# A change to a kernel

A Trainium2 kernel in raw Bass. Each change is traced through the code before it is run; then its result is given, and at the end why.

## The inputs

The reference program's inputs, by name, type and shape:

~~~text
r_dense_features: float32 [2048, 128]
ids: int32 [2048, 26]
tbl_0: float32 [12500, 128]
tbl_1: float32 [12500, 128]
tbl_2: float32 [1250, 128]
tbl_3: float32 [125000, 128]
tbl_4: float32 [1000, 128]
tbl_5: float32 [1000, 128]
tbl_6: float32 [1000, 128]
tbl_7: float32 [1250, 128]
tbl_8: float32 [1000, 128]
tbl_9: float32 [1000, 128]
tbl_10: float32 [1000, 128]
tbl_11: float32 [1000, 128]
tbl_12: float32 [1250, 128]
tbl_13: float32 [12500, 128]
tbl_14: float32 [1000, 128]
tbl_15: float32 [1250, 128]
tbl_16: float32 [1000, 128]
tbl_17: float32 [1250, 128]
tbl_18: float32 [1000, 128]
tbl_19: float32 [1000, 128]
tbl_20: float32 [12500, 128]
tbl_21: float32 [1000, 128]
tbl_22: float32 [12500, 128]
tbl_23: float32 [1250, 128]
tbl_24: float32 [12500, 128]
tbl_25: float32 [1250, 128]
W_top1: float32 [479, 512]
b_top1: float32 [512]
W_top2: float32 [512, 256]
b_top2: float32 [256]
W_top3: float32 [256, 1]
~~~

## The kernel

This version passes the check below. Lines that stand in the diff are not repeated here, as marked.

~~~python
from contextlib import ExitStack
import concourse.bass as bass
from concourse import mybir
F32 = mybir.dt.float32
F32R = mybir.dt.float32r
U32 = mybir.dt.uint32
I32 = mybir.dt.int32
ACT = mybir.ActivationFunctionType
ALU = mybir.AluOpType
P = 128
NT = 26
# ... lines 12 to 19 stand in the diff
TPP = 2
CW = TPP * P
STEPS = 8
H = STEPS // TPP
GQ = TPP * Q // STEPS
TG = 4
NK = (NF - 1) // 2
ROW = NF - 1
KT = 3
# ... lines 29 to 43 stand in the diff
    sizes = [n // parts + (j < n % parts) for j in range(parts)]
# ... lines 45 to 88 stand in the diff
            ("weigh", u), ("mlp3", u)]
def dlrm_tower(nc, dense, dense_cols, ids, ids_rows, ids_rows_extra, gathered, picked, w1_pairs, w1_dense, b1, w2, b2, w3, z_dram,
               out):
    B, D = dense.shape
    TILES = B // P
    NP = TILES // TPP
    N1 = w1_dense.shape[1]
    N2 = w2.shape[1]
    M1 = N1 // P
    M2 = N2 // P
    V = picked[0].shape[0]
    VC = 8
# ... lines 101 to 126 stand in the diff
        def psum(name, shape):
            return ctx.enter_context(nc.psum_tensor(name, shape, F32))
        def sem(name):
            return ctx.enter_context(nc.semaphore(name))
        ident = sb("ident", [P, P])
        idx = sb("idx", [P, TILES, NT], U32)
        x = sb("x", [P, XR, TG, D])
        with nc.sbuf_tensor("arrived", [P, OH + EXTRA, TD], F32) as arrived:
            pass
        table_lo = sb("table_lo", [P, OH, TD], F32R)
        w1_lo = sb("w1_lo", [P, KT + 1, N1], F32R)
        zt_lo = sb("zt_lo", [P, KT + 1, CW], F32R)
        table_hi = sb("table_hi", [P, OH, TD], F32R)
        w1_hi = sb("w1_hi", [P, KT + 1, N1], F32R)
# ... lines 141 to 147 stand in the diff
        w2_sb = sb("w2_sb", [P, M1, N2])
        w3_sb = sb("w3_sb", [P, M2])
        b1_sb = sb("b1_sb", [P, M1])
        b2_sb = sb("b2_sb", [P, M2])
        h12 = sb("h12", [P, M1 + M2, CW])
        h2w = sb("h2w", [P, CW])
        ones = sb("ones", [P, 1])
        y_sb = sb("y_sb", [1, 2, CW])
# ... lines 156 to 166 stand in the diff
            ks = slice(half * (KT + 1) // 2, (half + 1) * (KT + 1) // 2)
            high.append(w1_hi[0:VP, ks].rearrange("p k n -> p (k n)"))
            low.append(w1_lo[0:VP, ks].rearrange("p k n -> p (k n)"))
        high.append(zt_hi[0:VP].rearrange("p k n -> p (k n)"))
# ... lines 171 to 182 stand in the diff
        row_id_ready = sem("row_id_ready")
        raw_loaded = [sem(f"raw_loaded{i}") for i in range(OH + EXTRA)]
        high_ready = sem("high_ready")
        low_ready = sem("low_ready")
        w1_loaded = sem("w1_loaded")
# ... lines 188 to 194 stand in the diff
        dense_moved = sem("dense_moved")
# ... lines 196 to 216 stand in the diff
            def load_table(k):
                for first, end in LOADS:
                    sp.dma_start(raws[k][first:end], picked[k].rearrange("(p c) d -> p (c d)", c=VC)[first:end])\
                        .then_inc(raw_loaded[k], 16)
            def store_z(t):
                sp.wait_ge(dots_moved[0], (t + 1) * (H // 2))
                sp.wait_ge(dots_moved[1], (t + 1) * (H // 2))
                if t >= 2:
                    sp.wait_ge(zt_loaded[t % 2], (t // 2) * 16 * (KT + 1))
                for s in range(S):
                    sp.dma_start(zd[t % 2, 0:NF * ROW, s].rearrange("(f g) q -> f g q", f=NF),
                                 zs[NF * s:NF * s + NF, t % 2, s % PLANES, 0:ROW, :])\
                        .then_inc(z_stored[t % 2], 16)
# ... lines 230 to 240 stand in the diff
                    n = min(FPK, ROW - FPK * k)
                    first = FPK * k * NF + 1
                    rows = lines[first:first + n * NF].rearrange("(f g) b -> f g b", f=n)[:, 0:NK]
                    sp.dma_start(zt[u][0:n * NK, k, tl * P:(tl + 1) * P], rows).then_inc(zt_loaded[tl], 16)
                n = ROW - FPK * (KT - 1)
# ... lines 246 to 252 stand in the diff
            sp.dma_start(w2_sb[:], w2.rearrange("(k p) n -> p k n", p=P)).then_inc(weights_loaded, 16)
            with nc.allow_non_contiguous_dma(reason="a few hundred words, once"):
# ... lines 255 to 261 stand in the diff
                u, tl = divmod(t, TPP)
                store_z(t)
                if tl == 0 and u >= 2:
                    store_y(u - 2)
                load_z(t)
            store_z(TILES - 2)
            store_y(NP - 3)
            load_z(TILES - 2)
            store_z(TILES - 1)
            load_z(TILES - 1)
            store_y(NP - 2)
            store_y(NP - 1)
            for stored in y_stored:
                sp.wait_ge(stored, NP // 2 * 16)
        @block.gpsimd
        def _(pool):
            nc.gpsimd.iota(row_id[:], pattern=[[1, VC]], base=0, channel_multiplier=VC,
                           allow_small_or_imprecise_dtypes=True).then_inc(row_id_ready, 1)
            nc.gpsimd.memset(ident[:], 0.0).then_inc(ident_zeroed, 1)
            nc.gpsimd.memset(ones[:], 1.0).then_inc(ones_ready, 1)
            pool.wait_ge(ident_zeroed, 1)
            nc.gpsimd.affine_select(out=ident[:], in_=ident[:], compare_op=ALU.not_equal, fill=1.0, base=0,
                                    pattern=[[-1, P]], channel_multiplier=1).then_inc(ident_ready, 1)
# ... lines 285 to 291 stand in the diff
                    pool.indirect_dma_start(
                        x[:, n % XR, i, :], None, table,
                        bass.IndirectOffsetOnAxis(ap=idx[:, v * TPP + tl, f:f + 1], axis=0))\
# ... lines 295 to 328 stand in the diff
                    pe.wait_ge(dots_moved[k % 2], u * H + k // 2)
                for q in range(GQ):
                    four = xt[:, u % 2, (k * GQ + q) * S:(k * GQ + q + 1) * S, :].rearrange("p s f -> p (s f)")
                    mm = nc.tensor.matmul(ps_g[0:S * NF, k % 2, q, 0:S * NF], four, four, start=True, stop=True)
                mm.then_inc(dots_ready, 1)
            def mlp1(u):
                pe.wait_ge(zt_ready, u + 1)
                if u == 0:
# ... lines 337 to 345 stand in the diff
                        cols = zt_hl[u][z][0:rows, k, :]
                        if k < KT:
                            cols = cols.rearrange("p (t s q) -> p s t q", t=TPP, s=S)
# ... lines 349 to 372 stand in the diff
        @block.scalar
        def _(act):
            def load_dense(v):
                if v >= DN:
                    act.wait_ge(zt_ready, v - DN + 1)
                act.dma_start(dn[:, v % DN, :], dense_cols[v]).then_inc(dense_loaded[v % DN], 16)
            def load_ids_b(v, h):
                ks = slice(*OH_HALVES[h])
# ... lines 381 to 412 stand in the diff
                t = u * TPP + tl
                if g == 0 and t >= 2:
                    act.wait_ge(z_stored[t % 2], (t // 2) * 16 * S)
                for s, first, end in PIECES:
                    rows = slice(first, end)
                    last = nc.scalar.copy(zs[rows, t % 2, s % PLANES, :, g * GQ:(g + 1) * GQ],
                                          ps_g[rows, k % 2, :, s * NF:(s + 1) * NF].rearrange("p q g -> p g q"))
                last.then_inc(dots_moved[0], 1)
            def move_w1():
                act.wait_ge(w1_loaded, 32)
                nc.scalar.copy(w1_hi[0:KP, 0:KT, :], w1_raw[0:KP, 0:KT, :]).then_inc(w1_high_ready, 1)
                nc.scalar.copy(w1_hi[:, KT, :], w1_raw[:, KT, :]).then_inc(w1_high_ready, 1)
            def move_mlp1(u):
# ... lines 426 to 477 stand in the diff
            def move_dots(u, k):
                dve.wait_ge(dots_ready, u * STEPS + k + 1)
                tl, g = divmod(k, H)
                t = u * TPP + tl
                if g == 1 and t >= 2:
                    dve.wait_ge(z_stored[t % 2], (t // 2) * 16 * S)
                for s, first, end in PIECES:
                    rows = slice(first, end)
                    last = nc.vector.tensor_copy(zs[rows, t % 2, s % PLANES, :, g * GQ:(g + 1) * GQ],
                                                 ps_g[rows, k % 2, :, s * NF:(s + 1) * NF]
                                                 .rearrange("p q g -> p g q"))
                last.then_inc(dots_moved[1], 1)
            def split_w1():
                dve.wait_ge(w1_high_ready, 1)
                nc.vector.tensor_tensor(out=w1_lo[0:KP, 0:KT, :], in0=w1_raw[0:KP, 0:KT, :],
                                        in1=w1_hi[0:KP, 0:KT, :].bitcast(F32), op=ALU.subtract).then_inc(w1_ready, 1)
                dve.wait_ge(w1_high_ready, 2)
                nc.vector.tensor_tensor(out=w1_lo[:, KT, :], in0=w1_raw[:, KT, :],
                                        in1=w1_hi[:, KT, :].bitcast(F32), op=ALU.subtract).then_inc(w1_ready, 1)
# ... lines 497 to 503 stand in the diff
                    dve.wait_ge(loaded, (u + 1) * (16 * (KT + 1)))
                nc.vector.tensor_copy(hi[0:KP, 0:KT, :], zt[u][0:KP, 0:KT, :]).then_inc(zt_high_ready, 1)
                dve.wait_ge(zt_high_ready, 2 * u + 1)
                nc.vector.tensor_tensor(out=lo[:, KT, :], in0=dn[:, u % DN, :], in1=hi[:, KT, :].bitcast(F32),
                                        op=ALU.subtract)
                dve.wait_ge(zt_high_ready, 2 * u + 2)
                nc.vector.tensor_tensor(out=lo[0:KP, 0:KT, :], in0=zt[u][0:KP, 0:KT, :],
# ... lines 511 to 530 stand in the diff
                    serve[work[0]](*work[1:])
def kernel(**inputs):
    import numpy as _np
    import concourse.bacc as _bacc
    from concourse import mybir as _mybir
    from concourse.bass_utils import run_bass_kernel_spmd as _run
    nc = _bacc.Bacc("TRN2", target_bir_lowering=False, num_devices=1, dynamic_dma_scratch_size=8192)
    ids = _np.asarray(inputs["ids"])
    dense = _np.asarray(inputs["r_dense_features"])
    w1 = _np.asarray(inputs["W_top1"])
    B = ids.shape[0]
    tiles = B // P
    pairs = tiles // TPP
    rows = [inputs[f"tbl_{f}"].shape[0] for f in range(NT)]
    smallest = [f for f in range(NT) if rows[f] == min(rows)]
    picked = smallest[-OH:]
    extra = smallest[-OH - EXTRA:-OH]
    gathered = [f for f in range(NT) if f not in picked + extra] + extra[::-1]
    feature = [0] + [1 + t for t in gathered + picked]
    row = {}
    for i in range(NF):
        for j in range(i + 1, NF):
            row[i, j] = row[j, i] = len(row) // 2
    pair_of = [(f, f + k) if f + k < ROW else (f + 1, f + k - ROW) for f in range(NF - 1) for k in range(1, NK + 1)]
    pair_of += [(NF - 1, k) for k in range(NF - 1 - NK, NF - 1)]
    order = _np.array([row[feature[f], feature[g]] for f, g in pair_of])
    given = {f"tbl_{f}": _np.asarray(inputs[f"tbl_{f}"]) for f in range(NT)}
    given.update({name: _np.asarray(inputs[name]) for name in ["b_top1", "W_top2", "b_top2", "W_top3"]})
    given["dense"] = dense
    given["ids"] = ids
    given["w1_pairs"] = w1[order]
    given["w1_dense"] = w1[len(row) // 2:]
    given["dense_cols"] = dense.reshape(Q, S, pairs, TPP, -1).transpose(2, 4, 1, 3, 0).reshape(pairs, -1, CW)
    given["ids_rows"] = ids[:, picked].reshape(P, pairs, TPP, OH).transpose(1, 3, 2, 0).reshape(pairs, OH, CW)
    given["ids_rows_extra"] = ids[:, extra].reshape(P, pairs, TPP, EXTRA).transpose(1, 3, 2, 0)[:EARLY]\
        .reshape(EARLY, EXTRA, CW)
    arrays, a = {}, {}
    for name, value in given.items():
        value = _np.ascontiguousarray(value)
        arrays[f"in_{name}"] = value
        a[name] = nc.dram_tensor(f"in_{name}", value.shape, _mybir.dt.from_np(value.dtype), kind="ExternalInput").ap()
    z = nc.dram_tensor("z_scratch", (NF * (ROW + 1) + 1, S, TPP * Q), _mybir.dt.float32, kind="Internal").ap()
    out = nc.dram_tensor("out_y", (B,), _mybir.dt.float32, kind="ExternalOutput").ap()
    dlrm_tower(nc, a["dense"], a["dense_cols"], a["ids"], a["ids_rows"], a["ids_rows_extra"], [(t, a[f"tbl_{t}"]) for t in gathered],
               [a[f"tbl_{t}"] for t in picked + extra], a["w1_pairs"], a["w1_dense"], a["b_top1"], a["W_top2"],
               a["b_top2"], a["W_top3"], z, out)
    r = _run(nc, [arrays], core_ids=[0])
    y = r.results[0]["out_y"].reshape(pairs, S, TPP, Q)
    return _np.ascontiguousarray(y.transpose(3, 1, 0, 2)).reshape(B, 1)
~~~

## The check

Each version is built for the chip and then run in the instruction-level simulator with its race detector on. The run must end, and the outputs must be finite and agree with the reference within bounds. A version can fail by a data race, a semaphore race, a deadlock, NaN or inf, wrong values, a read of memory that it has not written, or a refusal by the build. The simulator fills memory that was never written with NaN and refuses most reads of bytes that still belong to an earlier tile. The race detector takes semaphore waits and drains, with what follows from them, as order. Queue order serves between TensorE's matmuls and transposes, except in the row-tile case below; on another engine it does not order a compute instruction's write after an earlier compute instruction's read, whatever the distance. It also counts as data races, when nothing orders them, two engines on one PSUM bank and 32-partition quadrant, reads included; two matmuls from different row tiles of one tiling mode into one bank and quadrant; and two Pool instructions in which different Q7 cores both read or both write the same 16 partitions, the cores being counted from each operand's start partition. A wait on an engine's compute instruction covers its earlier compute instructions. Most reads of SBUF or PSUM bytes last written under another tensor's name are refused, padding included.

## Change 1, to the kernel above

~~~diff
--- before.py
+++ after.py
@@ -12,8 +12,7 @@
 NF = NT + 1
 OH = 9
 EXTRA = 3
-EXTRA_OF = [3, 3]
-EARLY = len(EXTRA_OF)
+EARLY = 2
 NX = NF - OH
 S = 4
 Q = P // S
@@ -29,15 +28,16 @@
 FPK = NF // KT
 KP = FPK * NK
 XR = 5
+TB = 4
 DN = 3
 PLANES = 2
 PIECES = [(0, 0, NF), (1, 0, 2 * NF), (2, 32, 64), (2, 64, 3 * NF), (3, 64, 4 * NF)]
 LOADS = [(0, 112), (112, 125)]
 OH_HALVES = [(0, -(-OH // 2)), (-(-OH // 2), OH)]
+JOBS = [(k, min(k + 2, OH)) for k in range(0, OH, 2)]
+EARLY_IDS = [(0, 2), (2, 4), (4, 7), (7, OH)]
 def extras(v):
-    return EXTRA_OF[v] if v < EARLY else 0
-def picks_of(v):
-    return list(range(OH, OH + extras(v))) + list(range(OH)) if v else list(range(OH + extras(v)))
+    return EXTRA if v < EARLY else 0
 def groups_of(v):
     n = NX - 1 - extras(v)
     parts = -(-n // TG)
@@ -45,44 +45,53 @@
     return [(1 + sum(sizes[:j]), sizes[j]) for j in range(parts)]
 def shared(n, steps, k):
     return range(n * k // steps, n * (k + 1) // steps)
+def turns_of(v):
+    return [("turn", v, tl, j) for tl in range(TPP) for j in range(len(groups_of(v)))]
 def first_features():
-    works = [("table", 0), ("table", 1), ("dense", 0)]
-    turns = [("turn", 0, tl, j) for tl in range(TPP) for j in range(len(groups_of(0)))]
-    picks = picks_of(0)
-    done = 0
-    for k in picks:
-        works.append(("pick", 0, k))
+    turns = turns_of(0) + turns_of(1)
+    works = [("table", 0), ("begin",), ("table", 1), ("dense", 0), ("both", 0), ("table", 2), ("dense", 1)]
+    for k in range(1, OH + EXTRA):
+        works += [("both", k), turns[k - 1]]
         if k + 2 < OH + EXTRA:
             works.append(("table", k + 2))
-        n = max(0, (k - 1) * len(turns) // (len(picks) - 2))
-        works += turns[done:n]
-        done = max(done, n)
-    return works + turns[done:]
-def phase(u, pairs):
+    works.append(("w1",))
+    return works, turns[OH + EXTRA - 1:]
+def phase(u, pairs, late):
     v = u + 1
-    more = v < pairs
+    more = EARLY <= v < pairs
     works = [("dense", v)] if more else []
-    picks = picks_of(v) if more else []
-    turns = [("turn", v, tl, j) for tl in range(TPP) for j in range(len(groups_of(v)))] if more else []
+    picks = [("pick", v, j) for j in range(len(JOBS))] if more else []
+    turns = turns_of(v) if more else []
+    slots = [[turns[n] for n in shared(len(turns), STEPS, k)] for k in range(STEPS)]
+    if u == 0:
+        for n, k in enumerate((0, 3, 6)):
+            slots[k].append(late[n])
+        late = late[3:]
+    elif u == 1:
+        for n, turn in enumerate(late):
+            slots[n].insert(0, turn)
+    elif v == pairs:
+        slots[1] += late[:1]
+        slots[2] += late[1:]
+    if v == pairs - 1:
+        late = slots[STEPS - 1]
+        slots[STEPS - 1] = []
     if u >= 2:
         works.append(("weigh", u - 2))
     for k in range(STEPS):
-        works += [("pick", v, picks[n]) for n in shared(len(picks), STEPS, k)]
+        works += [picks[n] for n in shared(len(picks), STEPS, k)]
         if k == 1 and u >= 2:
             works.append(("mlp3", u - 2))
         if k == H and u:
             works.append(("split", u - 1))
         if k == H + 2 and u and more:
             works.append(("mlp2", u - 1))
-        now = [turns[n] for n in shared(len(turns), STEPS, k)]
-        works += now[:1] + [("dots", u, k)] + now[1:]
+        works += slots[k][:1] + [("dots", u, k)] + slots[k][1:]
         if k == H + 1 and u and more:
             works.append(("mlp1", u - 1))
         if k == STEPS - 2 and u + 2 < pairs:
             works.append(("load_dense", u + 2))
-        if k == STEPS - 2 and not u:
-            works.append(("w1",))
-    return works
+    return works, late
 def last_perceptrons(pairs):
     u = pairs - 1
     return [("mlp1", u - 1), ("mlp2", u - 1), ("split", u), ("weigh", u - 1), ("mlp1", u), ("mlp3", u - 1), ("mlp2", u),
@@ -101,26 +110,47 @@
     VP = V // VC
     HALF = VC // 2
     TD = VC * D
+    PW = 4 * CW
     assert D == P and V == VP * VC and VP <= P and NF * NK == NF * (NF - 1) // 2
-    program = first_features()
+    program, late = first_features()
     for u in range(NP):
-        program += phase(u, NP)
+        works, late = phase(u, NP, late)
+        program += works
     program += last_perceptrons(NP)
-    inflow = [work for work in program if work[0] in ("pick", "turn")]
-    place = {work: n for n, work in enumerate(inflow)}
-    picks = [work for work in inflow if work[0] == "pick"]
-    pick_place = {work: n for n, work in enumerate(picks)}
+    inflow = [work for work in program if work[0] in ("both", "pick", "turn")]
+    layers = {"mlp1": M1, "mlp2": M2, "mlp3": 1}
+    made = []
+    for work in program:
+        if work[0] in layers:
+            made += [work + (m,) for m in range(layers[work[0]])]
+        elif work in inflow:
+            made.append(work)
+    place = {work: n for n, work in enumerate(made)}
     last_of = {}
-    for n, work in enumerate(inflow):
-        for tl in range(TPP):
-            if work[0] == "pick" or work[2] == tl:
-                last_of[work[1], tl] = n
+    for work in inflow:
+        pairs = range(EARLY) if work[0] == "both" else work[1:2]
+        for v in pairs:
+            for tl in range(TPP):
+                if work[0] != "turn" or work[2] == tl:
+                    last_of[v, tl] = place[work]
+    banks, room_after, used_by = {}, {}, [-1] * TB
+    for n, work in enumerate(made):
+        first = sum(len(taken) for taken in banks.values())
+        banks[work] = [(first + i) % TB for i in range(len(range(*JOBS[work[2]])) if work[0] == "pick" else 1)]
+        room_after[work] = max(used_by[bank] for bank in banks[work]) + 1
+        for bank in banks[work]:
+            used_by[bank] = n
+    portions = []
+    for work in inflow:
+        if work[0] != "turn":
+            wide = work[0] == "both" or len(range(*JOBS[work[2]])) == 2
+            n = PW // (2 * CW if wide else CW)
+            portions += [(work, c, n) for c in range(0, VC, n)]
+    portion_place = {portion[:2]: n for n, portion in enumerate(portions)}
+    inner = [sum(p[1] + p[2] < VC for p in portions[:n + 1]) for n in range(len(portions))]
     groups = [(v, tl, j) for v in range(NP) for tl in range(TPP) for j in range(len(groups_of(v)))]
     group_place = {group: n for n, group in enumerate(groups)}
     landed = [sum(groups_of(g[0])[g[2]][1] for g in groups[n % XR:n + 1:XR]) for n in range(len(groups))]
-    layers = [work + (m,) for work in program if work[0] in ("mlp1", "mlp2", "mlp3")
-              for m in range({"mlp1": M1, "mlp2": M2, "mlp3": 1}[work[0]])]
-    layer_place = {layer: n for n, layer in enumerate(layers)}
     with ExitStack() as ctx:
         def sb(name, shape, dt=F32):
             return ctx.enter_context(nc.sbuf_tensor(name, shape, dt))
@@ -141,7 +171,7 @@
         zt_hi = sb("zt_hi", [P, KT + 1, CW], F32R)
         row_id = sb("row_id", [P, VC])
         ids_b = sb("ids_b", [P, OH, CW], I32)
-        onehot = sb("onehot", [P, VC, CW], F32R)
+        onehot = sb("onehot", [P, 2, PW], F32R)
         xt = sb("xt", [P, 2, CW, NF])
         dn = sb("dn", [P, DN, CW])
         zs = sb("zs", [P, 2, PLANES, NF, Q])
@@ -156,11 +186,12 @@
         h1 = h12[:, 0:M1]
         h2 = h12[:, M1:M1 + M2]
         w1_hl = [w1_hi, w1_lo]
-        zt_hl = [(zt_hi, zt_lo)] * (NP - 1)
-        zt_hl.append([part[:, 0].rearrange("p (k n) -> p k n", n=CW) for part in (table_hi, table_lo)])
+        zt_hl = [(zt_hi, zt_lo)] * (NP - 2)
+        for k in range(2):
+            zt_hl.append([part[:, k].rearrange("p (k n) -> p k n", n=CW) for part in (table_hi, table_lo)])
         w1_raw = arrived[:, OH:OH + 2].rearrange("p t (k n) -> p (t k) n", n=N1)
-        zt = [arrived[:, OH + 2 if u < NP - 1 else 0].rearrange("p (k n) -> p k n", n=CW) for u in range(NP)]
-        assert (KT + 1) * N1 == 2 * TD and (KT + 1) * CW == TD and EARLY * EXTRA <= M1 + M2 and EXTRA == 3
+        zt = [arrived[:, OH + 2 if u < NP - 2 else u - (NP - 2)].rearrange("p (k n) -> p k n", n=CW) for u in range(NP)]
+        assert (KT + 1) * N1 == 2 * TD and (KT + 1) * CW == TD and EARLY * EXTRA == M1 + M2 and EXTRA == 3
         high = [table_hi[0:VP, k] for k in range(OH)]
         low = [table_lo[0:VP, k] for k in range(OH)]
         for half in range(2):
@@ -171,12 +202,18 @@
         low.append(zt_lo[0:VP].rearrange("p k n -> p (k n)"))
         tables = [(high[k], low[k]) for k in range(OH + EXTRA)]
         raws = [arrived[0:VP, k] for k in range(OH + EXTRA)]
-        ids_extra = [h12[:, EXTRA * v:EXTRA * (v + 1)].rearrange("p k n -> p (k n)").bitcast(I32) for v in range(EARLY)]
+        ids_rooms = [ids_b[:].rearrange("p k n -> p (k n)")[:, 4 * CW * i:4 * CW * (i + 1)] for i in range(2)]
+        ids_rooms += [room[:, 0:n * EARLY * CW].bitcast(I32) for room, n in
+                      ((zs[:, 0:2].rearrange("p i r g q -> p (i r g q)"), 3),
+                       (zs[:, 0:2].rearrange("p i r g q -> p (i r g q)")[:, 3 * EARLY * CW:], OH - 7),
+                       (h12[:].rearrange("p k n -> p (k n)"), EXTRA))]
+        early_ids = [room.rearrange("p (v k n) -> p v k n", v=EARLY, n=CW) for room in ids_rooms]
+        early_part = {k: (i, k - first) for i, (first, end) in enumerate(EARLY_IDS + [(OH, OH + EXTRA)])
+                      for k in range(first, end)}
         ZR = NF * ROW + 1
         zd = z_dram.rearrange("r s q -> (r s q)")[0:2 * ZR * P].rearrange("(i r s q) -> i r s q", i=2, s=S, q=Q)
-        ps_t = psum("ps_t", [P, 2, TG * P])
+        ps = psum("ps", [P, TB, TG * P])
         ps_g = psum("ps_g", [P, 2, GQ, P])
-        ps_m = psum("ps_m", [P, 2, 2 * CW])
         ident_zeroed = sem("ident_zeroed")
         ident_ready = sem("ident_ready")
         ones_ready = sem("ones_ready")
@@ -188,7 +225,7 @@
         w1_high_ready = sem("w1_high_ready")
         w1_ready = sem("w1_ready")
         weights_loaded = sem("weights_loaded")
-        ids_extra_loaded = sem("ids_extra_loaded")
+        early_ids_loaded = [sem(f"early_ids_loaded{i}") for i in range(len(EARLY_IDS) + 1)]
         ids_b_loaded = [sem(f"ids_b_loaded{i}") for i in range(2)]
         idx_loaded = sem("idx_loaded")
         dense_loaded = [sem(f"dense_loaded{i}") for i in range(DN)]
@@ -196,21 +233,19 @@
         x_loaded = [sem(f"x_loaded{i}") for i in range(XR)]
         onehot_made = sem("onehot_made")
         onehot_used = sem("onehot_used")
-        tp_ready = sem("tp_ready")
-        tp_moved = sem("tp_moved")
+        ps_ready = sem("ps_ready")
+        ps_moved = sem("ps_moved")
         dots_ready = sem("dots_ready")
         dots_moved = [sem(f"dots_moved{i}") for i in range(2)]
         z_stored = [sem(f"z_stored{i}") for i in range(2)]
         zt_loaded = [sem(f"zt_loaded{i}") for i in range(TPP)]
         zt_high_ready = sem("zt_high_ready")
         zt_ready = sem("zt_ready")
-        mlp_ready = sem("mlp_ready")
-        mlp_moved = sem("mlp_moved")
         h2w_begun = sem("h2w_begun")
         h2w_ready = sem("h2w_ready")
         y_stored = [sem(f"y_stored{i}") for i in range(2)]
         def bank_of_layer(u, layer, m):
-            return ps_m[:, layer_place[layer, u, m] % 2, 0:CW]
+            return ps[:, banks[layer, u, m][0], 0:CW]
         block = ctx.enter_context(nc.Block())
         @block.sync
         def _(sp):
@@ -230,11 +265,11 @@
             def load_z(t):
                 u, tl = divmod(t, TPP)
                 if u == 0 and tl == 0:
-                    sp.wait_ge(tp_ready, place["pick", EARLY - 1, OH + 2] + 1)
-                elif tl == 0 and u == NP - 1:
-                    sp.wait_ge(tp_ready, len(inflow))
-                elif tl == 0:
-                    sp.wait_ge(mlp_ready, layer_place["mlp1", u - 1, M1 - 1] + 1)
+                    sp.wait_ge(ps_ready, place["both", OH + 2] + 1)
+                elif tl == 0 and u == NP - 2:
+                    sp.wait_ge(ps_ready, place["pick", NP - 1, 0] + 1)
+                elif tl == 0 and u < NP - 2:
+                    sp.wait_ge(ps_ready, place["mlp1", u - 1, M1 - 1] + 1)
                 sp.wait_ge(z_stored[t % 2], (t // 2 + 1) * 16 * S)
                 lines = zd[t % 2].rearrange("r s q -> r (s q)")
                 for k in range(KT):
@@ -246,7 +281,7 @@
                 rows = lines[ROW * ROW + ROW - NK:ROW * ROW + ROW]
                 sp.dma_start(zt[u][n * NK:(n + 1) * NK, KT - 1, tl * P:(tl + 1) * P], rows).then_inc(zt_loaded[tl], 16)
             def store_y(u):
-                sp.wait_ge(mlp_moved, layer_place["mlp3", u, 0] + 1)
+                sp.wait_ge(ps_moved, place["mlp3", u, 0] + 1)
                 sp.dma_start(out[u * CW:(u + 1) * CW].rearrange("(o b) -> o b", o=1), y_sb[:, u % 2]).then_inc(y_stored[u % 2], 16)
             for k in range(OH + EXTRA):
                 load_table(k)
@@ -255,7 +290,7 @@
                 sp.dma_start(w3_sb[:], w3.rearrange("(k p) o -> p (k o)", p=P)).then_inc(weights_loaded, 16)
                 sp.dma_start(b1_sb[:], b1.rearrange("(k p) -> p k", p=P)).then_inc(weights_loaded, 16)
                 sp.dma_start(b2_sb[:], b2.rearrange("(k p) -> p k", p=P)).then_inc(weights_loaded, 16)
-            sp.wait_ge(tp_ready, max(place["pick", EARLY - 1, OH], place["pick", EARLY - 1, OH + 1]) + 1)
+            sp.wait_ge(ps_ready, place["both", OH + 1] + 1)
             sp.dma_start(w1_raw[0:KP, 0:KT], w1_pairs.rearrange("(k p) n -> p k n", k=KT)).then_inc(w1_loaded, 16)
             sp.dma_start(w1_raw[:, KT], w1_dense).then_inc(w1_loaded, 16)
             for t in range(TILES - TPP):
@@ -285,7 +320,7 @@
             pool.wait_ge(idx_loaded, 16)
             for n, (v, tl, j) in enumerate(groups):
                 if n >= XR:
-                    pool.wait_ge(tp_ready, place[("turn",) + groups[n - XR]] + 1)
+                    pool.wait_ge(ps_ready, place[("turn",) + groups[n - XR]] + 1)
                 first, count = groups_of(v)[j]
                 for i in range(count):
                     f, table = gathered[first - 1 + i]
@@ -295,34 +330,44 @@
                         .then_inc(x_loaded[n % XR], 16)
         @block.tensor
         def _(pe):
-            def pick(v, k):
-                n = place["pick", v, k]
-                pn = pick_place["pick", v, k]
-                if n >= 2:
-                    pe.wait_ge(tp_moved, n - 1)
-                if v == 0:
-                    pe.wait_ge(low_ready, k + 1)
-                for c in range(VC):
-                    if c % HALF == 0:
-                        pe.wait_ge(onehot_made, 2 * pn + c // HALF + 1)
-                    for part in (1, 0):
-                        mm = nc.tensor.matmul(ps_t[:, n % 2, 0:CW], tables[k][part][:, c * D:(c + 1) * D], onehot[0:VP, c, :],
-                                              start=(c == 0 and part == 1), stop=(c == VC - 1 and part == 0))
-                    if c == HALF - 1:
-                        mm.then_inc(onehot_used, 1)
-                mm.then_inc(tp_ready, 1)
+            def wait_for_room(*work):
+                if room_after[work] > 0:
+                    pe.wait_ge(ps_moved, room_after[work])
+            def portion_of(work, c, n):
+                at = portion_place[work, c]
+                ks = range(*JOBS[work[2]]) if work[0] == "pick" else [work[1]]
+                width = EARLY * CW if work[0] == "both" else CW
+                pe.wait_ge(onehot_made, at + 1)
+                for i in range(n):
+                    for m, k in enumerate(ks):
+                        first = (i * len(ks) + m) * width
+                        for part in (1, 0):
+                            mm = nc.tensor.matmul(ps[:, banks[work][m], 0:width],
+                                                  tables[k][part][:, (c + i) * D:(c + i + 1) * D],
+                                                  onehot[0:VP, at % 2, first:first + width],
+                                                  start=(c + i == 0 and part == 1),
+                                                  stop=(c + i == VC - 1 and part == 0))
+                mm.then_inc(*((onehot_used, 1) if c + n < VC else (ps_ready, 1)))
+            def both(k):
+                wait_for_room("both", k)
+                pe.wait_ge(low_ready, k + 1)
+                for c in range(0, VC, 2):
+                    portion_of(("both", k), c, 2)
+            def pick(v, j):
+                wait_for_room("pick", v, j)
+                size = PW // (CW * len(range(*JOBS[j])))
+                for c in range(0, VC, size):
+                    portion_of(("pick", v, j), c, size)
             def turn(v, tl, j):
-                n = place["turn", v, tl, j]
                 g = group_place[v, tl, j]
-                if n >= 2:
-                    pe.wait_ge(tp_moved, n - 1)
+                wait_for_room("turn", v, tl, j)
                 pe.wait_ge(x_loaded[g % XR], 16 * landed[g])
                 for i in range(groups_of(v)[j][1]):
-                    mm = nc.tensor.transpose(ps_t[:, n % 2, i * P:(i + 1) * P], x[:, g % XR, i, :], ident[:])
-                mm.then_inc(tp_ready, 1)
+                    mm = nc.tensor.transpose(ps[:, banks["turn", v, tl, j][0], i * P:(i + 1) * P], x[:, g % XR, i, :], ident[:])
+                mm.then_inc(ps_ready, 1)
             def dots(u, k):
                 if k % H == 0:
-                    pe.wait_ge(tp_moved, last_of[u, k // H] + 1)
+                    pe.wait_ge(ps_moved, last_of[u, k // H] + 1)
                 if k == 0:
                     pe.wait_ge(dense_moved, u + 1)
                 if u or k >= 2:
@@ -337,9 +382,7 @@
                     pe.wait_ge(w1_ready, 2)
                     pe.wait_ge(weights_loaded, 16 * 4)
                 for m in range(M1):
-                    n = layer_place["mlp1", u, m]
-                    if n >= 2:
-                        pe.wait_ge(mlp_moved, n - 1)
+                    wait_for_room("mlp1", u, m)
                     products = [(k, w, z) for k in range(KT + 1) for w, z in ((1, 0), (0, 1), (0, 0))]
                     for k, w, z in products:
                         rows = KP if k < KT else D
@@ -349,24 +392,24 @@
                         mm = nc.tensor.matmul(bank_of_layer(u, "mlp1", m), w1_hl[w][0:rows, k, m * P:(m + 1) * P],
                                               cols, start=((k, w, z) == products[0]),
                                               stop=((k, w, z) == products[-1]))
-                    mm.then_inc(mlp_ready, 1)
+                    mm.then_inc(ps_ready, 1)
             def mlp2(u):
                 for m in range(M2):
-                    pe.wait_ge(mlp_moved, layer_place["mlp2", u, m] - 1)
+                    wait_for_room("mlp2", u, m)
                     for k in range(M1):
                         if m == 0 and k == M1 - 1:
-                            pe.wait_ge(mlp_moved, layer_place["mlp1", u, M1 - 1] + 1)
+                            pe.wait_ge(ps_moved, place["mlp1", u, M1 - 1] + 1)
                         mm = nc.tensor.matmul(bank_of_layer(u, "mlp2", m), w2_sb[:, k, m * P:(m + 1) * P], h1[:, k, :],
                                               start=(k == 0), stop=(k == M1 - 1))
-                    mm.then_inc(mlp_ready, 1)
+                    mm.then_inc(ps_ready, 1)
             def mlp3(u):
                 pe.wait_ge(h2w_ready, u + 1)
-                pe.wait_ge(mlp_moved, layer_place["mlp3", u, 0] - 1)
+                wait_for_room("mlp3", u, 0)
                 mm = nc.tensor.matmul(bank_of_layer(u, "mlp3", 0)[0:1], ones[:], h2w[:], start=True, stop=True)
-                mm.then_inc(mlp_ready, 1)
+                mm.then_inc(ps_ready, 1)
             pe.wait_ge(ident_ready, 1)
             pe.wait_ge(ones_ready, 1)
-            serve = {"pick": pick, "turn": turn, "dots": dots, "mlp1": mlp1, "mlp2": mlp2, "mlp3": mlp3}
+            serve = {"both": both, "pick": pick, "turn": turn, "dots": dots, "mlp1": mlp1, "mlp2": mlp2, "mlp3": mlp3}
             for work in program:
                 if work[0] in serve:
                     serve[work[0]](*work[1:])
@@ -381,32 +424,50 @@
                 act.dma_start(ids_b[:, ks, :].rearrange("p k n -> p (k n)"),
                               ids_rows[v:v + 1, ks].rearrange("o k n -> o (k n)")
                               .to_broadcast([P, (ks.stop - ks.start) * CW])).then_inc(ids_b_loaded[h], 16)
-            def load_ids_extra(v):
-                act.dma_start(ids_extra[v], ids_rows_extra[v:v + 1].rearrange("o k n -> o (k n)")
-                              .to_broadcast([P, EXTRA * CW])).then_inc(ids_extra_loaded, 16)
+            def load_early_ids(i):
+                rows = ids_rows[0:EARLY, slice(*EARLY_IDS[i])] if i < len(EARLY_IDS) else ids_rows_extra
+                for v in range(EARLY):
+                    act.dma_start(early_ids[i][:, v].rearrange("p k n -> p (k n)"),
+                                  rows[v:v + 1].rearrange("o k n -> o (k n)").to_broadcast([P, rows.shape[1] * CW]))\
+                        .then_inc(early_ids_loaded[i], 16)
             def round_table(k):
                 act.wait_ge(raw_loaded[k], 16 * len(LOADS))
                 nc.scalar.copy(high[k], raws[k]).then_inc(high_ready, 1)
+            def round_next_table(k):
+                if k + 1 < OH + EXTRA:
+                    round_table(k + 1)
+                if k + 3 <= len(EARLY_IDS):
+                    load_early_ids(k + 3)
             def move_dense(v):
                 if v >= 2:
                     act.wait_ge(dots_ready, (v - 1) * STEPS)
                 act.wait_ge(dense_loaded[v % DN], 16 * (v // DN + 1))
                 nc.scalar.copy(xt[:, v % 2].rearrange("p (tq s) f -> p s tq f", s=S)[:, :, :, 0],
                                dn[:, v % DN, :].rearrange("p (s tq) -> p s tq", s=S)).then_inc(dense_moved, 1)
-            def move_pick(v, k):
-                n = place["pick", v, k]
-                act.wait_ge(tp_ready, n + 1)
+            def move_both(k):
+                n = place["both", k]
+                act.wait_ge(ps_ready, n + 1)
                 feature = NX + k if k < OH else NX - 1 - (k - OH)
-                nc.scalar.copy(xt[:, v % 2, :, feature], ps_t[:, n % 2, 0:CW]).then_inc(tp_moved, 1)
-                for h, (_, end) in enumerate(OH_HALVES):
-                    if k == end - 1 and v + 1 < NP:
+                nc.scalar.copy(xt[:].rearrange("p i b f -> p (i b) f")[:, :, feature], ps[:, banks["both", k][0], :]).then_inc(ps_moved, 1)
+                if k == EARLY_IDS[1][1] - 1:
+                    for h in range(len(OH_HALVES)):
+                        load_ids_b(EARLY, h)
+            def move_pick(v, j):
+                n = place["pick", v, j]
+                first, end = JOBS[j]
+                act.wait_ge(ps_ready, n + 1)
+                for m, k in enumerate(range(first, end)):
+                    last = nc.scalar.copy(xt[:, v % 2, :, NX + k], ps[:, banks["pick", v, j][m], 0:CW])
+                last.then_inc(ps_moved, 1)
+                for h, (_, stop) in enumerate(OH_HALVES):
+                    if first < stop <= end and v + 1 < NP:
                         load_ids_b(v + 1, h)
             def move_turn(v, tl, j):
                 n = place["turn", v, tl, j]
                 first, count = groups_of(v)[j]
-                act.wait_ge(tp_ready, n + 1)
+                act.wait_ge(ps_ready, n + 1)
                 nc.scalar.copy(xt[:, v % 2, tl * P:(tl + 1) * P, first:first + count],
-                               ps_t[:, n % 2, 0:count * P].rearrange("p (f b) -> p b f", f=count)).then_inc(tp_moved, 1)
+                               ps[:, banks["turn", v, tl, j][0], 0:count * P].rearrange("p (f b) -> p b f", f=count)).then_inc(ps_moved, 1)
             def move_dots(u, k):
                 act.wait_ge(dots_ready, u * STEPS + k + 1)
                 tl, g = divmod(k, H)
@@ -426,52 +487,66 @@
                 if u == 0:
                     act.wait_ge(weights_loaded, 16 * 4)
                 for m in range(M1):
-                    act.wait_ge(mlp_ready, layer_place["mlp1", u, m] + 1)
+                    act.wait_ge(ps_ready, place["mlp1", u, m] + 1)
                     nc.scalar.activation(h1[:, m, :], bank_of_layer(u, "mlp1", m), ACT.Relu,
-                                         bias=b1_sb[:, m:m + 1]).then_inc(mlp_moved, 1)
+                                         bias=b1_sb[:, m:m + 1]).then_inc(ps_moved, 1)
             def move_mlp2(u):
                 for m in range(M2):
-                    act.wait_ge(mlp_ready, layer_place["mlp2", u, m] + 1)
+                    act.wait_ge(ps_ready, place["mlp2", u, m] + 1)
                     nc.scalar.activation(h2[:, m, :], bank_of_layer(u, "mlp2", m), ACT.Relu,
-                                         bias=b2_sb[:, m:m + 1]).then_inc(mlp_moved, 1)
+                                         bias=b2_sb[:, m:m + 1]).then_inc(ps_moved, 1)
             def move_mlp3(u):
-                act.wait_ge(mlp_ready, layer_place["mlp3", u, 0] + 1)
+                act.wait_ge(ps_ready, place["mlp3", u, 0] + 1)
                 if u >= 2:
                     act.wait_ge(y_stored[u % 2], (u // 2) * 16)
-                nc.scalar.copy(y_sb[:, u % 2, :], bank_of_layer(u, "mlp3", 0)[0:1]).then_inc(mlp_moved, 1)
+                nc.scalar.copy(y_sb[:, u % 2, :], bank_of_layer(u, "mlp3", 0)[0:1]).then_inc(ps_moved, 1)
             act.dma_start(idx[:].rearrange("p t f -> p (t f)"),
                           ids.bitcast(U32).rearrange("(p t) f -> p (t f)", p=P)).then_inc(idx_loaded, 16)
-            load_ids_b(0, 0)
+            load_early_ids(0)
             load_dense(0)
-            load_ids_b(0, 1)
-            for v in range(EARLY):
-                load_ids_extra(v)
+            load_early_ids(1)
+            round_table(0)
+            load_early_ids(2)
             load_dense(1)
-            serve = {"table": round_table, "dense": move_dense, "pick": move_pick, "turn": move_turn, "dots": move_dots,
+            serve = {"table": round_next_table, "both": move_both, "dense": move_dense, "pick": move_pick, "turn": move_turn, "dots": move_dots,
                      "load_dense": load_dense, "w1": move_w1, "mlp1": move_mlp1, "mlp2": move_mlp2, "mlp3": move_mlp3}
             for work in program:
                 if work[0] in serve and not (work[0] == "dots" and work[2] % 2):
                     serve[work[0]](*work[1:])
         @block.vector
         def _(dve):
-            def make_onehot(v, k):
-                pn = pick_place["pick", v, k]
-                if k < OH:
-                    dve.wait_ge(ids_b_loaded[0 if k < OH_HALVES[0][1] else 1], (v + 1) * 16)
-                    ids_k = ids_b[0:VP, k, :]
+            def make_onehots(at):
+                work, c, n = portions[at]
+                if work[0] == "both":
+                    i, k = early_part[work[1]]
+                    dve.wait_ge(early_ids_loaded[i], 16 * EARLY)
+                    ids_k = early_ids[i][0:VP, :, k, :]
+                    width = EARLY * CW
                 else:
-                    dve.wait_ge(ids_extra_loaded, 16 * EARLY)
-                    ids_k = ids_extra[v][0:VP, (k - OH) * CW:(k - OH + 1) * CW]
-                for c in range(VC):
-                    if c == 0 and pn:
-                        dve.wait_ge(onehot_used, pn)
-                    elif c == HALF and pn:
-                        w = picks[pn - 1]
-                        dve.wait_ge(tp_ready, place[w] + 1)
-                    last = nc.vector.tensor_scalar(onehot[0:VP, c, :], ids_k,
-                                                   row_id[0:VP, c:c + 1], None, ALU.is_equal)
-                    if c % HALF == HALF - 1:
-                        last.then_inc(onehot_made, 1)
+                    first, end = JOBS[work[2]]
+                    for h, half in enumerate(OH_HALVES):
+                        if first < half[1] and end > half[0]:
+                            dve.wait_ge(ids_b_loaded[h], (work[1] - EARLY + 1) * 16)
+                    ids_k = ids_b[0:VP, first:end, :]
+                    width = (end - first) * CW
+                if at >= 2:
+                    old, old_c, old_n = portions[at - 2]
+                    if old_c + old_n < VC:
+                        dve.wait_ge(onehot_used, inner[at - 2])
+                    else:
+                        dve.wait_ge(ps_ready, place[old] + 1)
+                for i in range(n):
+                    last = nc.vector.tensor_scalar(onehot[0:VP, at % 2, i * width:(i + 1) * width]
+                                                   .rearrange("p (k n) -> p k n", n=CW), ids_k,
+                                                   row_id[0:VP, c + i:c + i + 1], None, ALU.is_equal)
+                last.then_inc(onehot_made, 1)
+            def make_rest(*work):
+                at = portion_place[work, 0] + 2
+                while at < len(portions) and portions[at][0] == work:
+                    make_onehots(at)
+                    at += 1
+                for first in range(at, min(at + 2, len(portions))):
+                    make_onehots(first)
             def split_table(k):
                 dve.wait_ge(high_ready, k + 1)
                 nc.vector.tensor_tensor(out=low[k], in0=raws[k], in1=high[k].bitcast(F32), op=ALU.subtract).then_inc(low_ready, 1)
@@ -497,7 +572,7 @@
             def split_zt(u):
                 hi, lo = zt_hl[u]
                 if u:
-                    dve.wait_ge(mlp_ready, layer_place["mlp1", u - 1, M1 - 1] + 1)
+                    dve.wait_ge(ps_ready, place["mlp1", u - 1, M1 - 1] + 1)
                 dve.wait_ge(dense_loaded[u % DN], 16 * (u // DN + 1))
                 nc.vector.tensor_copy(hi[:, KT, :], dn[:, u % DN, :]).then_inc(zt_high_ready, 1)
                 for loaded in zt_loaded:
@@ -511,20 +586,22 @@
                                         in1=hi[0:KP, 0:KT, :].bitcast(F32), op=ALU.subtract).then_inc(zt_ready, 1)
             def weigh_h2(u):
                 if u:
-                    dve.wait_ge(mlp_ready, layer_place["mlp3", u - 1, 0] + 1)
-                dve.wait_ge(mlp_moved, layer_place["mlp2", u, 0] + 1)
+                    dve.wait_ge(ps_ready, place["mlp3", u - 1, 0] + 1)
+                dve.wait_ge(ps_moved, place["mlp2", u, 0] + 1)
                 nc.vector.tensor_scalar(h2w[:], h2[:, 0, :], w3_sb[:, 0:1], None, ALU.mult).then_inc(h2w_begun, 1)
                 dve.wait_ge(h2w_begun, u + 1)
-                dve.wait_ge(mlp_moved, layer_place["mlp2", u, M2 - 1] + 1)
+                dve.wait_ge(ps_moved, place["mlp2", u, M2 - 1] + 1)
                 nc.vector.scalar_tensor_tensor(out=h2w[:], in0=h2[:, 1, :], scalar=w3_sb[:, 1:2], in1=h2w[:],
                                                op0=ALU.mult, op1=ALU.add).then_inc(h2w_ready, 1)
-            def next_onehot(v, k):
-                pn = pick_place["pick", v, k] + 1
-                if pn < len(picks):
-                    make_onehot(*picks[pn][1:])
-            dve.wait_ge(row_id_ready, 1)
-            make_onehot(0, 0)
-            serve = {"table": split_table, "pick": next_onehot, "dots": move_dots, "w1": split_w1, "split": split_zt,
+            def begin():
+                dve.wait_ge(row_id_ready, 1)
+                make_onehots(0)
+                make_onehots(1)
+            def both(k):
+                make_rest("both", k)
+            def pick(v, j):
+                make_rest("pick", v, j)
+            serve = {"table": split_table, "begin": begin, "both": both, "pick": pick, "dots": move_dots, "w1": split_w1, "split": split_zt,
                      "weigh": weigh_h2}
             for work in program:
                 if work[0] in serve and not (work[0] == "dots" and work[2] % 2 == 0):
~~~

### Trace

1. The diff, hunk by hunk.
- Constants: `EARLY = 2`, `TB = 4`, `JOBS`, `EARLY_IDS`; `extras` is 3 for v < 2.
- Program: `both` works handle pairs 0 and 1 together, `turns_of` is added, and `phase` carries `late` turns.
- Bookkeeping: one list `made` with `place`, `banks`, `room_after`; also `portions` and `inner`.
- SBUF: `onehot` becomes [P, 2, 1024]; the last two `zt`/`zt_hl` use table slots 0 and 1; early ids live in `ids_b`, `zs` and `h12`.
- PSUM: `ps` of 4 banks replaces `ps_t` and `ps_m`.
- Semaphores: `ps_ready`/`ps_moved` replace the tp and mlp pairs; `early_ids_loaded` is a list.
- SP, Pool, PE, ACT, DVE: waits are rewritten to the new counts.

2. Sizes. (KT+1)·N1 = 2·TD = 2048 gives N1 = 512, so M1 = 4. EARLY·EXTRA = M1 + M2 = 6 gives M2 = 2. `onehot` keeps 2048 words. `ps` takes 4 banks and `ps_g` 2·8·128 words, 4 banks: eight in all. The `both` output of 512 fp32 fills exactly one bank, which the Trainium skill's PSUM page allows for one matmul.

3. Early ids: does each room fit, and who writes it? Rooms 0 and 1 hold 1024 words each of `ids_b`'s 2304. Those in `zs` take 1536 + 1024 = 2560 of 3456. The one in `h12` takes 1536 of 1536. ACT issues parts 0, 1, 2 directly, 3 at table 0 and 4 at table 1. DVE waits `early_ids_loaded[i]` at 32. Each is written and read under the same tensor's name.

4. Are rooms overwritten too soon? `load_ids_b(2, h)` comes after ACT has seen `ps_ready` for both 3. PE had waited for `onehot_made`, so the reads for k = 0..3 are over. Dots(0, 0) follows both 11 on PE, so ACT writes `zs` after all early reads. `h12` is first overwritten at mlp1(0), later still. Closed.

5. `onehot` portions: each both has c = 0, 2, 4, 6. Portion 4 waits `onehot_used >= inner[2] = 3`; portion 5 waits `ps_ready >= place[both 0] + 1`. `begin` makes 0 and 1, then each `make_rest` makes two of its own and two of the next. Job (8, 9) has portions c = 0, 4, and its `make_rest` starts at the next work. At the end `min` stops it. The DVE layout i·width with k inner matches PE's `(i * len(ks) + m) * width`. Job (4, 6) waits for both id halves. Closed, no circular wait either.

6. Turns. Pairs 0 and 1 have 14 gathered features, four groups per tile, 16 turns. Eleven run at the start; `late` has (1,0,3), (1,1,0..3). Phase 0 places three at k = 0, 3, 6; phase 1 puts two before dots(1, 0) and dots(1, 1). All tile 1 turns precede dots(1, 4). Pair NP-1 has ten turns; its last two go to phase NP-1 at k = 1 and 2, before dots 4. The `groups` order of gathers is kept. Dense(2) waits 8 dots before `xt[:, 0]` is overwritten.

7. Table slots reused for the last two pairs: does `split_zt(NP-2)` overwrite table 0 while PE reads it? Pick(NP-1, 0) stands at k = 1 of phase NP-2, and mlp1(NP-3) at k = 5. The DVE wait on `place["mlp1", u - 1, M1 - 1] + 1` covers it. `load_z` into `arrived[:, 0]` waits for that pick, and slot 1 follows on SP. w1's DMA waits both 10. Closed.

8. Bank reuse. `room_after` is the last user's index + 1, and ACT increments `ps_moved` once per entry of `made`, in the same order. So no PE write meets an ACT read in one `ps` bank.

9. The old room wait did a second job. Old mlp2: `pe.wait_ge(mlp_moved, layer_place["mlp2", u, m] - 1)`. With mlp1's four entries directly ahead in that list, it meant m = 0..2 moved, so `h1[:, 0..2]` were written; the explicit wait at `k == M1 - 1` covered `h1[:, 3]`. Now only `wait_for_room("mlp2", u, m)` precedes k = 0, 1, 2. Which entry does it name?

10. Middle trip. In phase u, mlp1(u-1) comes after k = 5. At k = 6, `shared(5, 8, 6)` = range(3, 4): pick job 3, two banks, then mlp2(u-1). With mlp1 on banks b, b+1, b+2, b+3, the pick takes b, b+1, and mlp2 m = 0 takes b+2, last used by mlp1 m = 2. The wait therefore covers h1[0..2]. Steady phases are ordered.

11. Last trip. Phase NP-1 has `more` false, so mlp1(NP-2) and mlp2(NP-2) run from `last_perceptrons`, which begins `("mlp1", u - 1), ("mlp2", u - 1)` with nothing between. mlp1 takes b..b+3; mlp2 m = 0 takes b again. `room_after` is the index of mlp1 m = 0, plus 1. PE waits only until h1[:, 0, :] has been written.

12. PE then runs the k = 1 matmul on `h1[:, 1, :]` and the k = 2 matmul on `h1[:, 2, :]`. ACT writes those in `nc.scalar.activation(h1[:, m, :], ...).then_inc(ps_moved, 1)` for m = 1 and 2. Could another PE wait reach them? mlp1's own waits for m = 1..3 name older bank users; the next wait, `place["mlp1", u, M1 - 1] + 1`, comes at k = 3, after both reads. `ps_ready` orders PE before ACT, not the reverse. Nothing orders these reads after the writes.

13. mlp2(NP-1) likewise: mlp1(NP-1) on b..b+3, mlp3(NP-2) on b, mlp2 m = 0 on b+1, whose user is mlp1 m = 1. The k = 2 read of `h1[:, 2, :]` is unordered too. The h2w wait of mlp3 concerns the pair before and does not help.

14. Weighing. Ids, one-hots, turns, table reuse and banks close, and no circular wait appears. The unordered reads of `h1` by PE against ACT's writes at the tail are absent from the wait graph on every schedule, whatever values result. The old bytes are finite, so wrong values would be only the timing-dependent consequence. The forecast is a data race in mlp2(NP-2), reported by the race detector.

Verdict before the run: it fails with a data race (chance of passing: 4 in 100).

### Result

The version failed with a data race.

~~~text
RaceCondition: Single-core race (core 0)
READ(h12) without proper synchronization with prior op WRITE(h12) which is Activation instruction #399, but this READ is only synchronized with Activation instructions through #398.
Prior Instruction I-4618 : ACT Activation wait:S[ps_ready]>=162 out=[dt.float32@h12_set+256:[[1536, 128], [1, 256]]] in=[dt.float32@ps_set+512:[[2048, 128], [1, 256]], dt.float32@b1_sb_set+1:[[4, 128], [1, 1]], 1, 0] func=ActivationFunctionType.Relu  update:S[ps_moved]++1
Current Instruction I-3894 :  PE Matmult out=[dt.float32@ps_set:[[2048, 128], [1, 256]]] in=[dt.float32@h12_set+256:[[1536, 128], [1, 256]], dt.float32@w2_sb_set+256:[[1024, 128], [1, 128]]] start_tensor_calc=False stop_tensor_calc=False tile_size=(128, 128) tile_position=(0, 0) 
~~~

## Trying a fix

Steps 11 and 12 found it: the m = 0, k = 1 matmul reads `h12` at +256, which ACT #399 writes. That entry needs `ps_moved` at 162; the room wait reaches only #398. A wait per `k` on mlp1's own entry also mends step 13's k = 2 read.

~~~diff
--- before.py
+++ after.py
@@ -398,6 +398,6 @@
                     wait_for_room("mlp2", u, m)
                     for k in range(M1):
-                        if m == 0 and k == M1 - 1:
-                            pe.wait_ge(ps_moved, place["mlp1", u, M1 - 1] + 1)
+                        if m == 0:
+                            pe.wait_ge(ps_moved, place["mlp1", u, k] + 1)
                         mm = nc.tensor.matmul(bank_of_layer(u, "mlp2", m), w2_sb[:, k, m * P:(m + 1) * P], h1[:, k, :],
                                               start=(k == 0), stop=(k == M1 - 1))
~~~

Each first read of `h1[:, k, :]` now follows ACT's increment for that slice, whatever banks were dealt out; m = 1 follows m = 0 on PE. ACT reaches each count after only the matching `ps_ready`, which PE has already raised, so no circular wait arises. No space or count changes. The remaining risk is a second fault hidden behind this one, though the h2, `h2w` and table reuse orders appear to close. Chance of passing: 91 in 100.

The patched version passed the check.

The pass confirms the missing order at `h1`; the patched version was not run on a chip. The patch cures the fault and gives up no part of the change. The k = 2 read for pair NP-1 has the same mend, which no run tested alone.

"After only the matching `ps_ready`" is false: `move_mlp1` also waits for `weights_loaded` at u = 0, and ACT's earlier works have other waits. The failing version already waited for all of mlp1 at k = 3.

## Why change 1 failed

The rule is that a read on one engine that must see another engine's write needs a wait, direct or through other waits, that covers the write. It comes from the message, and the Trainium skill's "The Big Picture" page says that engines run in parallel and synchronize only through semaphores.

Before the change, the old room wait covered `h1[:, 0..2]` for pair NP-2, the pair in the message. For the last pair, mlp3 stood between mlp1 and mlp2, so there it covered all four slices of `h1`.

A chip is exposed too: PE could read the previous pair's values. That was not run.

The trace in hindsight. Steps 9 to 12 decided it: the lost second role of the room wait, then the tail where mlp2 reuses the bank of mlp1 m = 0. The operands bear out step 11. Step 9's "directly ahead in that list" is false for the last pair alone, where mlp3 of pair NP-2 stood between; the forecast does not turn on it. Step 13's second place is not named by the message but recounts correctly. The places closed in steps 2 to 8 stand unchanged in the patched version, whose pass settles them for the simulator alone. No deciding step rested on left-out lines.

To carry over. When a wait that frees a buffer, here a PSUM bank, is renumbered, check which data reads the old count also ordered. Recount wherever the order of works differs, as at the tail, where works that stood between two layers drop out.
